# FFN stage: order and guards of the SyncE feature-stack traffic, and pacing of the ScalarE layer-norm pass

A Trainium2 kernel in raw Bass, reviewed for correctness before it was run.

## The reference

~~~python
import numpy as np
import jax
import jax.numpy as jnp
def _softmax(x, axis=-1):
    return jax.nn.softmax(x, axis=axis)
def _gelu(x):
    return jax.nn.gelu(x, approximate=True)
def _silu(x):
    return jax.nn.silu(x)
def _sigmoid(x):
    return jax.nn.sigmoid(x)
def _layernorm(x, axis=-1, eps=1e-05):
    m = jnp.mean(x, axis=axis, keepdims=True)
    v = jnp.var(x, axis=axis, keepdims=True)
    return (x - m) / jnp.sqrt(v + eps)
def _scatter_add(tgt, idx, src, axis=0):
    return tgt.at[idx].add(src)
def _segment_sum(src, seg, n):
    return jax.ops.segment_sum(src, seg, n)
kernel_name = 'mk_hybrid_d1_jaxref_r8_db9910'
def setup_inputs(seed: int=0):
    np.random.seed(seed)
    _w = jnp.asarray
    def _L0_attn_a_setup():
        import jax, jax.numpy as jnp
        import numpy as np
        D_MODEL = 256
        NUM_HEADS = 16
        DK = D_MODEL // NUM_HEADS
        key = jax.random.key(seed)
        kx, kq, kk, kv, ko = jax.random.split(key, 5)
        s = 1.0 / np.sqrt(D_MODEL)
        return {'x': jax.random.normal(kx, (4, 256, D_MODEL), dtype=jnp.float32), 'Wq': jax.random.normal(kq, (D_MODEL, D_MODEL), dtype=jnp.float32) * s, 'Wk': jax.random.normal(kk, (D_MODEL, D_MODEL), dtype=jnp.float32) * s, 'Wv': jax.random.normal(kv, (D_MODEL, D_MODEL), dtype=jnp.float32) * s, 'Wo': jax.random.normal(ko, (D_MODEL, D_MODEL), dtype=jnp.float32) * s}
    _L0_attn_a_in = _L0_attn_a_setup()
    def _L0_attn_b_setup():
        import jax, jax.numpy as jnp
        import numpy as np
        B, L, H, NH = (2, 256, 256, 16)
        K = H // NH
        EPS = 1e-05
        SCALE = K ** (-0.5)
        def _gla(q, k, v, g):
            def step(S, xs):
                q_t, k_t, v_t, g_t = xs
                S = jnp.exp(g_t)[:, :, None] * S + k_t[:, :, None] * v_t[:, None, :]
                o_t = jnp.einsum('bk,bkv->bv', q_t, S)
                return (S, o_t)
            S0 = jnp.zeros((q.shape[0], q.shape[2], v.shape[2]), dtype=q.dtype)
            xs = (jnp.swapaxes(q, 0, 1), jnp.swapaxes(k, 0, 1), jnp.swapaxes(v, 0, 1), jnp.swapaxes(g, 0, 1))
            _, o = jax.lax.scan(step, S0, xs)
            return jnp.swapaxes(o, 0, 1)
        key = jax.random.key(seed)
        k0, k1, k2, k3, k4 = jax.random.split(key, 5)
        std = 0.02
        return {'hidden_states': jax.random.normal(k0, (B, L, H), dtype=jnp.float32), 'Wq': jax.random.normal(k1, (K, H), dtype=jnp.float32) * std, 'Wk': jax.random.normal(k2, (K, H), dtype=jnp.float32) * std, 'Wog': jax.random.normal(k3, (H, H), dtype=jnp.float32) * std, 'Wig': jax.random.normal(k4, (H, H), dtype=jnp.float32) * std, 'g_weight': jnp.ones((H,), dtype=jnp.float32)}
    _L0_attn_b_in = _L0_attn_b_setup()
    def _L0_ffn_setup():
        import jax, jax.numpy as jnp
        import numpy as np
        HIDDEN = 256
        INTER = 1024
        COMPRESSION = 128.9
        def _n_ctrl(out_size, in_size):
            return max(16, int(out_size * in_size / COMPRESSION))
        def _catmull_rom_grid(n_ctrl, n_samples):
            t = np.linspace(0.0, n_ctrl - 1.0, n_samples, dtype=np.float64)
            i = np.clip(np.floor(t).astype(np.int64), 0, n_ctrl - 2)
            f = (t - i).astype(np.float32)
            idx = np.stack([np.clip(i + k, 0, n_ctrl - 1) for k in (-1, 0, 1, 2)], axis=0)
            return (jnp.asarray(idx.astype(np.int32)), jnp.asarray(f))
        def spline_reconstruct(control_points, out_size, in_size):
            n = out_size * in_size
            idx, f = _catmull_rom_grid(control_points.shape[0], n)
            p0, p1, p2, p3 = (control_points[idx[0]], control_points[idx[1]], control_points[idx[2]], control_points[idx[3]])
            f2 = f * f
            f3 = f2 * f
            w = 0.5 * (2.0 * p1 + (p2 - p0) * f + (2.0 * p0 - 5.0 * p1 + 4.0 * p2 - p3) * f2 + (3.0 * p1 - p0 - 3.0 * p2 + p3) * f3)
            return w.reshape(out_size, in_size)
        key = jax.random.key(seed)
        k0, k1, k2, k3 = jax.random.split(key, 4)
        hidden_states = jax.random.normal(k0, (4, 256, HIDDEN), dtype=jnp.float32)
        gate_cp = jax.random.normal(k1, (_n_ctrl(INTER, HIDDEN),), dtype=jnp.float32) * 0.02
        up_cp = jax.random.normal(k2, (_n_ctrl(INTER, HIDDEN),), dtype=jnp.float32) * 0.02
        down_cp = jax.random.normal(k3, (_n_ctrl(HIDDEN, INTER),), dtype=jnp.float32) * 0.02
        return {'hidden_states': hidden_states, 'gate_cp': gate_cp, 'up_cp': up_cp, 'down_cp': down_cp}
    _L0_ffn_in = _L0_ffn_setup()
    _d = {'L0_attn_a_x': _L0_attn_a_in['x'], 'L0_attn_a_Wq': _L0_attn_a_in['Wq'], 'L0_attn_a_Wk': _L0_attn_a_in['Wk'], 'L0_attn_a_Wv': _L0_attn_a_in['Wv'], 'L0_attn_a_Wo': _L0_attn_a_in['Wo'], 'L0_attn_b_Wq': _L0_attn_b_in['Wq'], 'L0_attn_b_Wk': _L0_attn_b_in['Wk'], 'L0_attn_b_Wog': _L0_attn_b_in['Wog'], 'L0_attn_b_Wig': _L0_attn_b_in['Wig'], 'L0_attn_b_g_weight': _L0_attn_b_in['g_weight'], 'L0_ffn_gate_cp': _L0_ffn_in['gate_cp'], 'L0_ffn_up_cp': _L0_ffn_in['up_cp'], 'L0_ffn_down_cp': _L0_ffn_in['down_cp']}
    _x0 = _d['L0_attn_a_x']
    _d['L0_attn_a_x'] = jax.random.normal(jax.random.fold_in(jax.random.key(seed), 1), (16, 256, 256), dtype=_x0.dtype)
    del _x0
    return _d
def reference(L0_attn_a_x, L0_attn_a_Wq, L0_attn_a_Wk, L0_attn_a_Wv, L0_attn_a_Wo, L0_attn_b_Wq, L0_attn_b_Wk, L0_attn_b_Wog, L0_attn_b_Wig, L0_attn_b_g_weight, L0_ffn_gate_cp, L0_ffn_up_cp, L0_ffn_down_cp):
    def _L0_attn_a_ref(x, Wq, Wk, Wv, Wo):
        import jax, jax.numpy as jnp
        import numpy as np
        D_MODEL = 256
        NUM_HEADS = 16
        DK = D_MODEL // NUM_HEADS
        B, S, D = x.shape
        H, dk = (NUM_HEADS, DK)
        q = (x @ Wq.T).reshape(B, S, H, dk).transpose(0, 2, 1, 3)
        k = (x @ Wk.T).reshape(B, S, H, dk).transpose(0, 2, 1, 3)
        v = (x @ Wv.T).reshape(B, S, H, dk).transpose(0, 2, 1, 3)
        scores = jnp.einsum('bhqd,bhkd->bhqk', q, k) / jnp.sqrt(jnp.float32(dk))
        causal = jnp.tril(jnp.ones((S, S), dtype=bool))
        scores = jnp.where(causal, scores, jnp.finfo(scores.dtype).min)
        probs = jax.nn.softmax(scores, axis=-1)
        attn = jnp.einsum('bhqk,bhkd->bhqd', probs, v)
        attn = attn.transpose(0, 2, 1, 3).reshape(B, S, D)
        return attn @ Wo.T
    def _L0_attn_b_ref(hidden_states, Wq, Wk, Wog, Wig, g_weight):
        import jax, jax.numpy as jnp
        import numpy as np
        B, L, H, NH = (2, 256, 256, 16)
        K = H // NH
        EPS = 1e-05
        SCALE = K ** (-0.5)
        def _gla(q, k, v, g):
            def step(S, xs):
                q_t, k_t, v_t, g_t = xs
                S = jnp.exp(g_t)[:, :, None] * S + k_t[:, :, None] * v_t[:, None, :]
                o_t = jnp.einsum('bk,bkv->bv', q_t, S)
                return (S, o_t)
            S0 = jnp.zeros((q.shape[0], q.shape[2], v.shape[2]), dtype=q.dtype)
            xs = (jnp.swapaxes(q, 0, 1), jnp.swapaxes(k, 0, 1), jnp.swapaxes(v, 0, 1), jnp.swapaxes(g, 0, 1))
            _, o = jax.lax.scan(step, S0, xs)
            return jnp.swapaxes(o, 0, 1)
        x = hidden_states
        q = x @ Wq.T
        k_sig = jax.nn.sigmoid(x @ Wk.T)
        q = jax.nn.silu(q) * SCALE
        gf = jax.nn.log_sigmoid(-k_sig)
        o = _gla(q, k_sig, x, gf)
        go = o @ Wog.T + x @ Wig.T
        rms = o * jax.lax.rsqrt(jnp.mean(o * o, axis=-1, keepdims=True) + EPS) * g_weight
        return rms * go * jax.nn.sigmoid(go)
    def _L0_ffn_ref(hidden_states, gate_cp, up_cp, down_cp):
        import jax, jax.numpy as jnp
        import numpy as np
        HIDDEN = 256
        INTER = 1024
        COMPRESSION = 128.9
        def _n_ctrl(out_size, in_size):
            return max(16, int(out_size * in_size / COMPRESSION))
        def _catmull_rom_grid(n_ctrl, n_samples):
            t = np.linspace(0.0, n_ctrl - 1.0, n_samples, dtype=np.float64)
            i = np.clip(np.floor(t).astype(np.int64), 0, n_ctrl - 2)
            f = (t - i).astype(np.float32)
            idx = np.stack([np.clip(i + k, 0, n_ctrl - 1) for k in (-1, 0, 1, 2)], axis=0)
            return (jnp.asarray(idx.astype(np.int32)), jnp.asarray(f))
        def spline_reconstruct(control_points, out_size, in_size):
            n = out_size * in_size
            idx, f = _catmull_rom_grid(control_points.shape[0], n)
            p0, p1, p2, p3 = (control_points[idx[0]], control_points[idx[1]], control_points[idx[2]], control_points[idx[3]])
            f2 = f * f
            f3 = f2 * f
            w = 0.5 * (2.0 * p1 + (p2 - p0) * f + (2.0 * p0 - 5.0 * p1 + 4.0 * p2 - p3) * f2 + (3.0 * p1 - p0 - 3.0 * p2 + p3) * f3)
            return w.reshape(out_size, in_size)
        gate_w = spline_reconstruct(gate_cp, INTER, HIDDEN)
        up_w = spline_reconstruct(up_cp, INTER, HIDDEN)
        down_w = spline_reconstruct(down_cp, HIDDEN, INTER)
        gate = jnp.einsum('bsh,ih->bsi', hidden_states, gate_w)
        up = jnp.einsum('bsh,ih->bsi', hidden_states, up_w)
        inter = jax.nn.silu(gate) * up
        return jnp.einsum('bsi,hi->bsh', inter, down_w)
    x = L0_attn_a_x
    x = x + _L0_attn_a_ref(_layernorm(x, axis=-1), L0_attn_a_Wq, L0_attn_a_Wk, L0_attn_a_Wv, L0_attn_a_Wo)
    x = x + _L0_ffn_ref(_layernorm(x, axis=-1), L0_ffn_gate_cp, L0_ffn_up_cp, L0_ffn_down_cp)
    x = x + _L0_attn_b_ref(_layernorm(x, axis=-1), L0_attn_b_Wq, L0_attn_b_Wk, L0_attn_b_Wog, L0_attn_b_Wig, L0_attn_b_g_weight)
    x = x + _L0_ffn_ref(_layernorm(x, axis=-1), L0_ffn_gate_cp, L0_ffn_up_cp, L0_ffn_down_cp)
    return x
_drawn_inputs = setup_inputs
def setup_inputs(seed=0):
    import zlib
    import numpy as np
    out = dict(_drawn_inputs(seed))
    spreads = {'L0_attn_b_g_weight': (1.0, 0.2)}
    factors = {'L0_attn_b_Wog': 2.934}
    for name, (base, spread) in spreads.items():
        noise = np.random.default_rng([zlib.crc32(name.encode()), seed]).standard_normal(out[name].shape)
        drawn = base * np.exp(spread * noise) if base else spread * noise
        out[name] = jnp.asarray(drawn.astype(out[name].dtype))
    for name, factor in factors.items():
        out[name] = (out[name] * factor).astype(out[name].dtype)
    return out
~~~

## The kernel before

This version passed the check below.

Parts that the change does not touch are left out, as marked.

~~~python
from contextlib import ExitStack
import numpy as np
import concourse.bass as bass
from concourse import mybir
ACT = mybir.ActivationFunctionType
ALU = mybir.AluOpType
AX = mybir.AxisListType
F32 = mybir.dt.float32
F32R = mybir.dt.float32r
BF16 = mybir.dt.bfloat16
P = 128
B = 16
S = 256
D = 256
NT = B * S // P
TB = S // P
CT = D // P
H = 16
DK = D // H
HH = 8
NP = H // 2
EPS = 1e-5
NEG = -3.0e38
INTER = 1024
MT = INTER // P
N_CTRL = 2033
WIN = 6
FRONT = 2
BACK = 3
N_CP = FRONT + N_CTRL + BACK
NF = 42
NFX = 3 * NF
NB = 14
FSTEP = P + 1
FROWS = 3 * FSTEP
KG = 16
GROUPS = (0, 16, 32, 64, 96)
CROSS = 48
NEAR = (64, 96)
GR = 112
AM = 3 * P
GROW = 2.0 ** 60
BIG = 3.0e38
LEAD = 2
LAG = 4
BEHIND = 3
WDN = D + 4
HALF = 64
K_S = 3 * DK
K_ST = K_S + 2
PR = HH // 2
# ... lines 52 to 113 left out
def build(nc, x, a_wq, a_wk, a_wv, a_wo, b_wq, b_wk, b_wog, b_wig, g_weight, cpw_in, psi_in, feat_in, mom_in,
          starts, out):
    outer = ExitStack()
    with outer:
        def sb(name, shape, dt, where=outer):
            return where.enter_context(nc.sbuf_tensor(name, shape, dt))
        sems = {}
        def sem(name):
            sems[name] = outer.enter_context(nc.semaphore(name))
            return sems[name]
        bank = [outer.enter_context(nc.psum_tensor(f"bank{n}", [P, 512], F32)) for n in range(4)]
        pair_a = outer.enter_context(nc.psum_tensor("pair_a", [P, 2, 512], F32))
        pair_b = outer.enter_context(nc.psum_tensor("pair_b", [P, 2, 512], F32))
# ... lines 127 to 129 left out
        X = sb("X", [P, NT, D], F32)
# ... lines 131 to 167 left out
        with ExitStack() as at:
# ... lines 169 to 180 left out
            V = sb("V", [P, 2, TB, H, 32], F32, at)
# ... lines 182 to 220 left out
        wdx = nc.dram_tensor("wdx", [INTER + 1, D], F32, kind="Internal").ap()
        fx = nc.dram_tensor("fx", [2, 3 * FROWS + P, 2 * S], F32, kind="Internal").ap()
# ... lines 223 to 262 left out
        N_STACK = 6
# ... lines 264 to 268 left out
        def ffn_semaphores():
# ... lines 270 to 281 left out
            f.xT, f.mp = own("xT", CT), own("mp", 1)
            f.gp, f.upp, f.dp = own("gp", MT), own("upp", MT), own("dp", MT + 1)
            f.pe = [f.xT, f.mp, f.gp, f.upp, f.dp]
            f.xw, f.mw, f.ld = own("xw", 64), own("mw", 32), own("ld", 16 * MT)
            f.sp = [f.xw, f.mw, f.ld]
# ... lines 287 to 329 left out
        PAIRS = B // 2
        READY = (4, 7, 10)
# ... lines 332 to 342 left out
            return run
        def run_gla(eng, period):
            period(0, 0, prev=False, prev2=False)
            period(1, 1, prev2=False)
            for n in range(2, B - 3):
                period(n, n % 2)
            period(B - 3, 1, nxt3=False)
            period(B - 2, 0, nxt3=False, nxt2=False)
            period(B - 1, 1, nxt3=False, nxt2=False, nxt=False)
            period(B, 0, nxt3=False, nxt2=False, nxt=False, cur=False)
        def rms_of(n):
            return rms if n < B - 1 else gx1
        def gate_of(n):
            return gact_o if n < B - 1 else gx0
        def out_bank(u, q):
            return ((bank_o, bank_y)[q][:, :], pair_b[:, q, :])[1 - u]
        block = outer.enter_context(nc.Block())
        @block.sync
        def _(sp):
            sp.dma_start(X[:, 0:TB, :], x_t[:, 0:TB, :]).then_inc(s_x[0], 16)
            for n, w in enumerate((a_wq, a_wk, a_wv, a_wo, b_wog, b_wig)):
                sp.dma_start(wnat[:, n], w.rearrange("(o p) c -> p o c", p=P)).then_inc(s_w, 16)
            for n, w in enumerate((b_wq, b_wk)):
                sp.dma_start(bnat[:, n, :], w).then_inc(s_w, 16)
            sp.dma_start(X[:, TB:2 * TB, :], x_t[:, TB:2 * TB, :]).then_inc(s_x[1], 16)
            sp.dma_start(cpw[:, :, :, :].rearrange("p w m k -> p (w m k)"), cpw_in).then_inc(s_cp, 16)
            sp.dma_start(flat[:, 14 * D:14 * D + MT * NF * WIN], psi_in).then_inc(s_cp, 16)
            sp.dma_start(X[:, 2 * TB:4 * TB, :], x_t[:, 2 * TB:4 * TB, :]).then_inc(s_x[2], 16)
            lead(sp, a_stk + a_md + f_.sp)
            sp.dma_start(mom[:, :, :], mom_in).then_inc(s_mom, 16)
            def stack_half(b, u, h, after_use=True):
                sp.wait_ge(a_qkh, upto(a_qkh, b, h + 1))
                sp.sem_inc(passed_sp, 1)
                sp.wait_ge(a_qkl, upto(a_qkl, b, h + 1))
                sp.sem_inc(passed_sp, 1)
                if after_use:
                    sp.wait_ge(a_stp, upto(a_stp, b - 2, 4 * h + 4))
                for a in range(2):
                    src = slice(HALF * a, HALF * a + HALF)
                    for r in range(3):
                        rows = slice(HALF * a + DK * r, HALF * a + DK * r + DK)
                        slots = slice(2 * r, 2 * r + 2) if r < 2 else slice(0, 4, 3)
                        sp.dma_start(stack[rows, u, h].bitcast(F32),
                                     stage[src, h, slots, :].bitcast(F32)).then_inc(a_stk[h], 16)
            def max_rows(b, u, h):
                sp.wait_ge(a_ml, upto(a_ml, b, h + 1))
                for a in range(2):
                    for n in range(2):
                        row = HALF * a + K_S + n
                        sp.dma_start(stack[row:row + 1, u, h, :, 0, :].bitcast(F32),
                                     mrow[PR * a:PR * a + PR, h, n, :].bitcast(F32)).then_inc(a_md[h], 16)
            for b in range(2):
                for h in range(2):
                    if not h:
                        sp.wait_ge(s_stack, 2 * b + 2)
                    if b and h:
                        max_rows(0, 0, 0)
                    stack_half(b, b, h, False)
            sp.wait_ge(s_c, 12)
            sp.dma_start(feat.rearrange("p r c -> p (r c)"), feat_in).then_inc(s_feat, 16)
            def store_down():
                sp.wait_ge(s_wdn, 5)
                sp.dma_start(wdx[0:INTER].rearrange("(n p) d -> p n d", p=P),
                             wdn[:, :, :, 0:D].rearrange("p q h d -> p (q h) d")).then_inc(s_wdx, 16)
                sp.dma_start(wdx[INTER:INTER + 1], wdn[0:1, 0, 0, 0:D]).then_inc(s_wdx, 16)
            def load_down(groups):
                sp.wait_ge(s_wdx, 32)
                for k in groups:
                    sp.dma_start(wd_lo[8 * k:8 * k + 8, :, :].bitcast(F32),
                                 wdx[64 * k + 1:64 * k + 65].rearrange("(m j) d -> j m d", j=8)).then_inc(s_wd, 16)
            def period(b, j, u, prev=True, nxt=True, nxt2=True, nxt3=True):
                if not isinstance(b, int) or b < B - 4:
                    ahead = bass.ds(TB * (b + 4), TB)
                    sp.dma_start(X[:, ahead, :], x_t[:, ahead, :]).then_inc(s_x[3], 16)
                max_rows(b, u, 1)
                if nxt2:
                    stack_half(b + 2, u, 0)
                if nxt and not nxt2:
                    load_down(range(KG // 2))
                if nxt:
                    max_rows(b + 1, 1 - u, 0)
                if nxt2:
                    stack_half(b + 2, u, 1)
                if isinstance(b, int) and b == 1:
                    store_down()
                    sp.wait_ge(s_zero, 1)
                    for half in range(2):
                        sp.dma_start(copies[half, :, D, :].rearrange("v (p k) -> v p k", k=32),
                                     zeros[48 * half:48 * half + 48, :]).then_inc(s_zeros, 16)
                if nxt and not nxt2:
                    f1_write_x(0, 0)
                    f1_write_moments(0, 0)
                    load_down(range(KG // 2, KG))
            copies = fx[:, 0:3 * FROWS, :].rearrange("u (v q) t -> u v q t", q=FROWS)
            def ffn(base, store, first):
                def write(u, slot, at, n, landed):
                    sp.dma_start(copies[u, 0:2, at:at + n, :].rearrange("v p t -> p v t"),
                                 fs[0:n, :, slot, :].bitcast(F32)).then_inc(landed, 16)
                    sp.dma_start(copies[u, 2, at:at + n, :], fs[0:n, 0, slot, :].bitcast(F32)).then_inc(landed, 16)
                def write_x(g, u):
                    sp.wait_ge(f_.xl, upto(f_.xl, base + g, CT))
                    sp.wait_ge(f_.ld, upto(f_.ld, base + g - 2, 16 * MT))
                    for c in range(CT):
                        write(u, c, P * c, P, f_.xw)
                def write_moments(g, u):
                    sp.wait_ge(f_.ml, upto(f_.ml, base + g, 1))
                    write(u, CT, 2 + 2 * FSTEP, P - 2, f_.mw)
                def read(g, u):
                    sp.wait_ge(f_.xw, upto(f_.xw, base + g, 64))
                    sp.wait_ge(f_.mw, upto(f_.mw, base + g, 32))
                    sp.wait_ge(f_.upp, upto(f_.upp, base + g - 1, 1))
                    for m in range(MT):
                        at = 2 + KG * m
                        rows = fx[u, at:at + 9 * FSTEP, :].rearrange("(r q) t -> r q t", q=FSTEP)[:, 0:NB, :]
                        sp.dma_start(stk[0:NFX, u, m, :].bitcast(F32), rows).then_inc(f_.ld, 16)
                def period(g, u, prev=True, nxt=True, nxt2=True, nxt3=True):
                    if nxt2 and prev:
                        write_x(g + 2, u)
                    if nxt:
                        read(g + 1, 1 - u)
                    if prev:
                        store(g - 1)
                    else:
                        first()
                    if nxt2:
                        write_moments(g + 2, u)
                return write_x, write_moments, read, run_pairs(period)
            def store(g):
                sp.wait_ge(f_.res, upto(f_.res, g + PAIRS, 2))
                sp.dma_start(out_t[:, bass.ds(2 * TB * g, 2 * TB), :],
                             X[:, bass.ds(2 * TB * g, 2 * TB), :]).then_inc(s_out, 16)
            def load_gla_constants():
                sp.wait_ge(a_res, upto(a_res, B - 1, 1))
                sp.dma_start(gw_row[:, :], g_weight.rearrange("(o c) -> o c", o=1).to_broadcast([P, D])
                             ).then_inc(s_gload, 16)
                sp.dma_start(win[:, :, :], starts).then_inc(s_gload, 16)
            f1_write_x, f1_write_moments, f1_read, run_f1 = ffn(0, lambda g: None, load_gla_constants)
            f2_write_x, f2_write_moments, f2_read, run_f2 = ffn(PAIRS, store, lambda: None)
            run_periods(sp, period)
            f1_write_x(1, 1)
            sp.wait_ge(s_zeros, 32)
            sp.wait_ge(a_stp, upto(a_stp, B - 2, NP))
            f1_read(0, 0)
            f1_write_moments(1, 1)
            f1_write_x(2, 0)
            sp.wait_ge(a_stp, upto(a_stp, B - 1, NP))
            run_f1(sp)
            f2_write_x(0, 0)
            f2_write_moments(0, 0)
            f2_read(0, 0)
            f2_write_x(1, 1)
            f2_write_moments(1, 1)
            f2_write_x(2, 0)
            run_f2(sp)
            for h in range(2):
                sp.wait_ge(f_.res, upto(f_.res, 2 * PAIRS - 1, h + 1))
                tok = slice(TB * (B - 2 + h), TB * (B - 1 + h))
                sp.dma_start(out_t[:, tok, :], X[:, tok, :]).then_inc(s_out, 16)
            sp.wait_ge(s_out, 16 * (PAIRS + 1))
        @block.gpsimd
        def _(pool):
            pool.memset(ident[:, :], 0.0).then_inc(s_ident, 1)
            pool.wait_ge(s_ident, 1)
            pool.affine_select(out=ident[:, :], in_=ident[:, :], compare_op=ALU.not_equal, fill=1.0, base=0,
                               pattern=[[-1, P]], channel_multiplier=1).then_inc(s_ident, 1)
            lead(pool, by_pool + f_.pool + g_.pool)
            pool.memset(causal_neg[:, :, :, :], 0.0).then_inc(s_const, 1)
            pool.memset(half_neg[:, :], -0.5).then_inc(s_const, 1)
            pool.memset(quarter[:, :], 0.25).then_inc(s_const, 1)
            pool.memset(V[:, :, :, :, DK:DK + 1], 1.0).then_inc(s_const, 1)
            pool.memset(V[:, :, :, :, DK + 1:32], 0.0).then_inc(s_const, 1)
            pool.wait_ge(s_const, 5)
            for n in range(2):
                i = pool.affine_select(out=causal_neg[:, n], in_=causal_neg[:, n], compare_op=ALU.is_ge,
                                       fill=NEG, base=HALF * n, pattern=[[-HALF, 2], [1, P]],
                                       channel_multiplier=-1)
            i.then_inc(s_const, 1)
            pool.wait_ge(s_ident, 2)
            pool.tensor_copy(ident16[:, :], ident[:, :]).then_inc(s_const, 1)
            pool.memset(zeros[:, :], 0.0).then_inc(s_zero, 1)
            def rstd(b, u):
                pool.wait_ge(a_ve, upto(a_ve, b, 1))
                pool.tensor_tensor(rs[:, u, :], ve[:, u, :], half_neg[:, 0:TB], ALU.pow).then_inc(a_rs, 1)
            def mask(b, p):
                pool.wait_ge(a_e, upto(a_e, b, p + 1))
                pool.sem_inc(passed_pool, 1)
                diag = prob[:, p % 4, :, 0:2 * P].rearrange("p h (t q) -> p h t q", t=2)
                pool.affine_select(out=diag, in_=diag, compare_op=ALU.is_ge, fill=0.0, base=0,
                                   pattern=[[0, 2], [0, 2], [1, P]], channel_multiplier=-1).then_inc(a_pm, 1)
            def factors(w):
                done = 4 * w
                pool.wait_ge(s_cp, 32)
                pool.wait_ge(s_prep_ps, 7)
                if w:
                    pool.wait_ge(s_c, done)
                pool.tensor_tensor(prod, psi, cpw[:, w].rearrange("p m (o k) -> p m o k", o=1)
                                   .to_broadcast([P, MT, NF, WIN]), ALU.mult).then_inc(s_c, 1)
                pool.wait_ge(s_c, done + 1)
                pool.tensor_tensor(prod[:, :, :, 0:3], prod[:, :, :, 0:3], prod[:, :, :, 3:6], ALU.add).then_inc(s_c, 1)
                pool.wait_ge(s_c, done + 2)
                pool.tensor_tensor(prod[:, :, :, 0], prod[:, :, :, 0], prod[:, :, :, 1], ALU.add).then_inc(s_c, 1)
                pool.wait_ge(s_c, done + 3)
                dst = cx[:, w, :, 0].bitcast(F32) if w < 2 else cd[:, :, :]
                pool.tensor_tensor(dst, prod[:, :, :, 0], prod[:, :, :, 2], ALU.add).then_inc(s_c, 1)
            def low_factors(w):
                pool.wait_ge(s_ch, w + 1)
                pool.tensor_tensor(cx[:, w, :, 2], cx[:, w, :, 0].bitcast(F32), cx[:, w, :, 1].bitcast(F32),
                                   ALU.subtract).then_inc(s_c, 1)
            rstd(0, 0)
            rstd(1, 1)
            pool.wait_ge(a_xn, upto(a_xn, 1, 2))
            for w in range(3):
                factors(w)
            for w in range(2):
                low_factors(w)
            rstd(2, 0)
            pool.wait_ge(s_prep_lo, 7)
            def period(b, j, u, prev=True, nxt=True, nxt2=True, nxt3=True):
                for p in range(NP):
                    mask(b, p)
                    if p == 4 and nxt3:
                        rstd(b + 3, 1 - u)
                    if p == 4 and nxt2 and not nxt3:
                        f1_rstd(0)
                    if p == 5 and nxt and not nxt2:
                        f1_rstd(1)
                    if p == 2 and not nxt:
                        f1_rstd(2)
            def ffn(base):
                def rstd4(g):
# ... lines 573 to 637 left out
        def _(pe):
# ... lines 639 to 890 left out
            def ffn(base, ahead, tail, first):
# ... lines 892 to 916 left out
                def period(g, u, prev=True, nxt=True, nxt2=True, nxt3=True):
                    for m in range(MT):
# ... lines 919 to 924 left out
                        pe.matmul(pair_b[:, m % 2, :], cst[:, 1, m, :], stk[0:NFX, u, m, :], start=True,
                                  stop=True).then_inc(f_.upp, 1)
                        if not prev:
                            first(m)
# ... lines 929 to 1069 left out
        def _(act):
# ... lines 1071 to 1094 left out
            def copy_v(b, u):
                act.wait_ge(a_vp, upto(a_vp, b, 1))
                act.wait_ge(a_pv, upto(a_pv, b - 2, NP))
                act.activation(V[:, u, :, :, 0:DK], bank_y[:, :].rearrange("p (t h w) -> p t h w", t=TB, h=H),
                               ACT.Copy).then_inc(a_v, 1)
            def exps(b, p):
                act.wait_ge(a_stp, upto(a_stp, b, p + 1))
                act.wait_ge(a_pv, upto(a_pv, b, p - 3))
                act.activation(prob[:, p % 4], pair_a[:, :, P:4 * P], ACT.Exp,
                               scale=DK ** -0.5).then_inc(a_e, 1)
            def copy_o(b, h):
                act.wait_ge(a_pv, upto(a_pv, b, 4 * h + 4))
                act.wait_ge(a_ot, upto(a_ot, b - 1, h + 1))
                act.activation(oT[:, h], bank_o[:, :].rearrange("p (g t) -> p g t", g=2),
                               ACT.Copy).then_inc(a_o, 1)
            def copy_att(b):
                act.wait_ge(a_atT, upto(a_atT, b, 1))
                act.wait_ge(a_y, upto(a_y, b - 1, 1))
                act.activation(attT_hi[:, :, :], bank_t[:, :].rearrange("p (c t) -> p c t", c=CT),
                               ACT.Copy).then_inc(a_ath, 1)
            def high_factors(w):
                act.wait_ge(s_c, 4 * w + 4)
                act.activation(cx[:, w, :, 1], cx[:, w, :, 0].bitcast(F32), ACT.Copy).then_inc(s_ch, 1)
            def store_factors(n):
                w, half = divmod(n, 2)
                act.wait_ge(s_ct, n + 1)
                act.activation(cst[:, w, 4 * half:4 * half + 4, :],
                               bank_y[0:NFX, :].rearrange("p (m k) -> p m k", m=4), ACT.Copy).then_inc(s_ce, 1)
            def store_down(half):
                act.wait_ge(s_ct, 5 + half)
                act.activation(cdT[:, 4 * half:4 * half + 4, :],
                               bank_p[0:NF, :].rearrange("p (m k) -> p m k", m=4), ACT.Copy).then_inc(s_ce, 1)
            def spread_rows(n):
                half, c = divmod(n, 2)
                blocks = slice(4 * half, 4 * half + 4)
                act.wait_ge(s_ct, 7 + n)
                src = (bank_p, bank_y)[c][:, :].rearrange("p (m k j) -> p m k j", m=4, j=8)
                for s in range(2):
                    dst = wdn[:, 1:4, c, 0:D].rearrange("p q (k m s) -> p m k q s", m=MT, s=2)
                    act.activation(dst[:, blocks, :, :, s], src[:, :, :, 4 * s:4 * s + 3], ACT.Copy)
                dst = wdn[:, 0, c, 1:D + 1].rearrange("p (k m s) -> p m k s", m=MT, s=2)
                act.activation(dst[:, blocks], src[:, :, :, 3::4], ACT.Copy).then_inc(s_wdn, 1)
                if n == 3:
                    act.wait_ge(s_wdn, 4)
                    act.activation(wdn[:, 0, :, 0:1], wdn[:, 0, :, D:D + 1], ACT.Copy).then_inc(s_wdn, 1)
            def high_down(n):
                act.wait_ge(s_wd, 256)
                rows = slice(2 * n, 2 * n + 2)
                act.activation(wd_hi[:, rows, :], wd_lo[:, rows, :].bitcast(F32), ACT.Copy).then_inc(s_wdh, 1)
            act.wait_ge(s_const, 5)
            for b in range(2):
                copy_xT(b, b, False)
                copy_qk(b, 0, b > 0)
                copy_qk(b, 1, b > 0)
                if b == 0:
                    copy_v(0, 0)
                if b == 1:
                    high_factors(0)
                    high_factors(1)
            def period(b, j, u, prev=True, nxt=True, nxt2=True, nxt3=True):
                for p in range(NP):
                    exps(b, p)
                    if isinstance(b, int) and b == 0:
                        if p < 4:
                            store_factors(p)
                        if p > 5:
                            store_down(p - 6)
                    if isinstance(b, int) and b == 1 and p < 2:
                        spread_rows(2 * p)
                        spread_rows(2 * p + 1)
                    if isinstance(b, int) and b == 1 and p == 4:
                        act.wait_ge(s_mom, 16)
                        act.activation(mom_hi[:, :, :], mom[:, :, :], ACT.Copy).then_inc(s_momh, 1)
                    if p == 7 and nxt2 and not nxt3:
                        f1_normalise(0)
                    if nxt and not nxt2:
                        if p in (2, 3):
                            f1_high_x(0, p - 2, (bank_t, bank_p)[p - 2])
                        if p == 5:
                            f1_high_moments(0, bank_p)
                        if p == 6:
                            f1_normalise(1)
                    if not nxt:
                        if p in (1, 7):
                            for c in range(CT):
                                f1_high_x(1 + p // 4, c, pair_b[:, c, :])
                        if p == 3:
                            f1_high_moments(1, pair_b[:, 0, :])
                        if p == 4:
                            f1_normalise(2)
                        if p in (2, 4, 6, 7):
                            high_down((p - 1) // 2)
                    if p == 0:
                        if prev:
                            copy_o(b - 1, 1)
                    if p == 2 and nxt2:
                        copy_xT(b + 2, u)
                    if p == 3:
                        if nxt2:
                            copy_qk(b + 2, 0)
                        if prev:
                            copy_att(b - 1)
                    if p == 4:
                        copy_o(b, 0)
                        if nxt:
                            copy_v(b + 1, 1 - u)
                    if p == 5 and nxt2:
                        copy_qk(b + 2, 1)
            attention = period
            def ffn(base, ahead, tail, first):
                def normalise4(g):
                    act.wait_ge(f_.mr, upto(f_.mr, base + g, 1))
                    act.wait_ge(f_.xT, upto(f_.xT, base + g - 1, CT))
                    act.sem_inc(passed_act, 1)
                    for t in range(2 * TB):
                        act.activation(xr[:, t, :], X[:, bass.ds(2 * TB * g + t, 1), :], ACT.Identity,
                                       bias=fnmr[:, t:t + 1], scale=frs[:, t:t + 1]).then_inc(f_.xn, 1)
                def high_x(g, c, src):
                    act.wait_ge(f_.xT, upto(f_.xT, base + g, c + 1))
                    act.wait_ge(f_.xw, upto(f_.xw, base + g - 1, 64))
                    act.activation(fs[:, 0, c, :], src[:, :], ACT.Copy).then_inc(f_.xh, 1)
                def high_moments(g, src):
                    act.wait_ge(f_.mp, upto(f_.mp, base + g, 1))
                    act.wait_ge(f_.mw, upto(f_.mw, base + g - 1, 32))
                    act.activation(fs[:, 0, CT, :], src[:, :], ACT.Copy).then_inc(f_.mh, 1)
                def silu(g, m):
                    act.wait_ge(f_.gp, upto(f_.gp, base + g, m + 1))
                    act.wait_ge(f_.up, upto(f_.up, base + g, m - 1))
                    act.activation(gact[:, m % 2, :], pair_a[:, m % 2, :], ACT.Silu).then_inc(f_.si, 1)
                def high_inner(g, m):
                    act.wait_ge(f_.up, upto(f_.up, base + g, m + 1))
                    if m < LAG:
                        act.wait_ge(f_.dp, upto(f_.dp, base + g - 1, m + 1 + MT - LAG + (m == LAG - 1)))
                    else:
                        act.wait_ge(f_.dp, upto(f_.dp, base + g, m + 1 - LAG))
                    act.activation(in_hi[:, m % LAG, :], inter[:, m % 2, :], ACT.Copy).then_inc(f_.ih, 1)
                def period(g, u, prev=True, nxt=True, nxt2=True, nxt3=True):
                    for m in range(MT):
                        if not prev:
                            first(m)
                        if m or prev:
                            high_inner(g if m else g - 1, (m - 1) % MT)
                        silu(g, m)
                        if m == BEHIND and nxt2:
                            high_moments(g + 2, bank_t)
                        if m == 5 and nxt3:
                            normalise4(g + 3)
                        if m == MT - 1 and nxt3:
                            high_x(g + 3, 0, bank_t)
                            high_x(g + 3, 1, bank_p)
                        if nxt and not nxt2:
                            ahead(m)
                        if not nxt:
                            tail(m)
                def run():
                    run_pairs(period)(act)
                    high_inner(PAIRS - 1, MT - 1)
                return normalise4, high_x, high_moments, run
            def g_high_turned(n, u, src=bank_t):
                act.wait_ge(g_.xT, upto(g_.xT, n, 1))
                act.wait_ge(g_.gi, upto(g_.gi, n - 2, 1))
                act.activation(gT_hi[:, u], src[:, :].rearrange("p (c t) -> p c t", c=CT),
                               ACT.Copy).then_inc(g_.xh, 1)
            def g_high_x(n, u):
                act.wait_ge(g_.xn, upto(g_.xn, n, 2))
                act.wait_ge(g_.o, upto(g_.o, n - 2, 2))
                act.activation(val[:, u, :, 0:D], gx[u], ACT.Copy).then_inc(g_.gh, 1)
            def g_norm(n, u):
                act.wait_ge(g_.mr, upto(g_.mr, n, 1))
                act.wait_ge(g_.xT, upto(g_.xT, n - 2, 1))
                act.wait_ge(g_.gh, upto(g_.gh, n - 2, 1))
                act.sem_inc(passed_act, 1)
                for t in range(TB):
                    act.activation(gx[u][:, t, :], X[:, bass.ds(TB * n + t, 1), :], ACT.Identity,
                                   bias=nmr[:, u, t:t + 1], scale=rs[:, u, t:t + 1]).then_inc(g_.xn, 1)
            def g_activate(n, u):
                g_project_used(n, u)
                g_decay_tanh(n, u)
                g_decays(n, u)
            def g_project_used(n, u):
                act.wait_ge(g_.qk, upto(g_.qk, n, 1))
                act.wait_ge(g_.kd, upto(g_.kd, n - 2, 1))
                act.activation(kt, bank_p[0:GR, S:2 * S], ACT.Tanh, scale=0.5).then_inc(g_.kt, 1)
                act.activation(qs[:, u], bank_p[0:GR, 0:S], ACT.Silu).then_inc(g_.qs, 1)
            def g_decay_tanh(n, u):
                act.wait_ge(g_.kt, upto(g_.kt, n, 1))
                act.activation(dt, kt, ACT.Tanh, bias=quarter[0:GR, :], scale=0.25).then_inc(g_.dt, 1)
                act.activation(ks[:, u], kt, ACT.Copy, bias=0.5 * KG ** -0.5, scale=0.5 * KG ** -0.5).then_inc(g_.ks, 1)
            def g_decays(n, u):
                act.wait_ge(g_.dt, upto(g_.dt, n, 1))
                for rows, cut in (((0, 32), P), ((32, CROSS), 0), ((NEAR[0], GR), 64)):
                    to, of = dec[rows[0]:rows[1], u], dt[rows[0]:rows[1]]
                    if cut:
                        to, of = (v.rearrange("p (w s) -> p w s", s=cut)[:, :, 1:] for v in (to, of))
                    i = act.activation(to, of, ACT.Copy, bias=0.5, scale=-0.5)
                i.then_inc(g_.de, 1)
            def g_high_values(n, u):
                act.wait_ge(g_.xw, upto(g_.xw, n, 1))
                act.wait_ge(g_.o, upto(g_.o, n - 2, 2))
                act.activation(val[:, u, :, D:2 * D], pair_a[:, 1, :].rearrange("p (t c) -> p t c", t=TB),
                               ACT.Copy).then_inc(g_.wh, 1)
            def g_squares(n, u):
                act.wait_ge(g_.vs, upto(g_.vs, n - 1, 1))
                for q in range(TB):
                    act.wait_ge(g_.o, upto(g_.o, n, q + 1))
                    if q:
                        act.wait_ge(g_.sq, upto(g_.sq, n, 1))
                    else:
                        act.wait_ge(g_.sq, upto(g_.sq, n - 1, 2))
                    act.activation(junk[:, :], out_bank(u, q)[:, 0:D], ACT.Square,
                                   accum_out=ssq[:, q:q + 1]).then_inc(g_.sq, 1)
            def g_gate(n, u):
                if n < B - 1:
                    act.wait_ge(g_.mu, upto(g_.mu, n - 1, 2))
                for q in range(TB):
                    i = act.activation(gate_of(n)[:, q, :], out_bank(u, q)[:, D:2 * D], ACT.Silu)
                i.then_inc(g_.gs, 1)
            def g_normalise(n, u):
                act.wait_ge(g_.rr, upto(g_.rr, n, 1))
                if n < B - 1:
                    act.wait_ge(g_.res, upto(g_.res, n - 1, 1))
                for q in range(TB):
                    act.activation(rms_of(n)[:, q, :], out_bank(u, q)[:, 0:D], ACT.Copy,
                                   scale=rr[:, q:q + 1]).then_inc(g_.rm, 1)
            def gla():
                g_high_values(0, 0)
                def period(n, u, prev2=True, prev=True, cur=True, nxt=True, nxt2=True, nxt3=True):
                    for c in range(CT):
                        if group(n, 4 + c) is not None:
                            f2_high_x(group(n, 4 + c), c, bank_t)
                    if group(n, 6) is not None and cur:
                        f2_high_moments(group(n, 6), bank_t)
                    if prev2:
                        g_normalise(n - 2, u)
                    if nxt2 and prev:
                        g_norm(n + 2, u)
                    if group(n, 3) is not None:
                        f2_normalise(group(n, 3))
                    if prev:
                        g_squares(n - 1, 1 - u)
                    if nxt2:
                        g_high_turned(n + 2, u)
                    if prev and cur:
                        g_gate(n - 1, 1 - u)
                    if nxt:
                        g_high_x(n + 1, 1 - u)
                        g_activate(n + 1, 1 - u)
                        g_high_values(n + 1, 1 - u)
                run_gla(act, period)
            def last_output(m):
                if m == 1:
                    g_gate(B - 1, 1)
                    g_normalise(B - 1, 1)
            def gla_start(m):
                if m == 2:
                    g_norm(0, 0)
                if m == 3:
# ... lines 1352 to 1379 left out
        def _(dve):
# ... lines 1381 to 1560 left out
            def ffn(base, ahead, tail, first):
# ... lines 1562 to 1585 left out
                def gated(g, m):
                    dve.wait_ge(f_.upp, upto(f_.upp, base + g, m + 1))
                    dve.wait_ge(f_.si, upto(f_.si, base + g, m + 1))
                    dve.wait_ge(f_.ih, upto(f_.ih, base + g, m - 1))
# ... lines 1590 to 1744 left out
def kernel(**inputs):
# ... lines 1746 to 1764 left out
    args = [nc.dram_tensor(n, a.shape, mybir.dt.from_np(a.dtype), kind="ExternalInput").ap()
            for n, a in arrays.items()]
    result = nc.dram_tensor("result", (B, S, D), F32, kind="ExternalOutput").ap()
# ... lines 1768 to 1770 left out
~~~

## The change

The change starts the load of the next pair's stacked features earlier in each FFN period. The load goes ahead of the `write_x` of the pair after it, and of the up-projection matmuls it waits only for the last one that used the same half of `stk`. On ScalarE the four-tile normalisation is split into two tiles after step 4 and two after step 5, so that it holds up the SiLU stream less. The arithmetic stays the same.

~~~diff
--- before.py
+++ after.py
@@ -449,18 +449,18 @@
                     write(u, CT, 2 + 2 * FSTEP, P - 2, f_.mw)
                 def read(g, u):
                     sp.wait_ge(f_.xw, upto(f_.xw, base + g, 64))
                     sp.wait_ge(f_.mw, upto(f_.mw, base + g, 32))
-                    sp.wait_ge(f_.upp, upto(f_.upp, base + g - 1, 1))
+                    sp.wait_ge(f_.upp, upto(f_.upp, base + g - 2, MT))
                     for m in range(MT):
                         at = 2 + KG * m
                         rows = fx[u, at:at + 9 * FSTEP, :].rearrange("(r q) t -> r q t", q=FSTEP)[:, 0:NB, :]
                         sp.dma_start(stk[0:NFX, u, m, :].bitcast(F32), rows).then_inc(f_.ld, 16)
                 def period(g, u, prev=True, nxt=True, nxt2=True, nxt3=True):
+                    if nxt:
+                        read(g + 1, 1 - u)
                     if nxt2 and prev:
                         write_x(g + 2, u)
-                    if nxt:
-                        read(g + 1, 1 - u)
                     if prev:
                         store(g - 1)
                     else:
                         first()
@@ -1201,13 +1201,13 @@
                     if p == 5 and nxt2:
                         copy_qk(b + 2, 1)
             attention = period
             def ffn(base, ahead, tail, first):
-                def normalise4(g):
+                def normalise4(g, tiles=range(2 * TB)):
                     act.wait_ge(f_.mr, upto(f_.mr, base + g, 1))
                     act.wait_ge(f_.xT, upto(f_.xT, base + g - 1, CT))
                     act.sem_inc(passed_act, 1)
-                    for t in range(2 * TB):
+                    for t in tiles:
                         act.activation(xr[:, t, :], X[:, bass.ds(2 * TB * g + t, 1), :], ACT.Identity,
                                        bias=fnmr[:, t:t + 1], scale=frs[:, t:t + 1]).then_inc(f_.xn, 1)
                 def high_x(g, c, src):
                     act.wait_ge(f_.xT, upto(f_.xT, base + g, c + 1))
@@ -1236,10 +1236,10 @@
                             high_inner(g if m else g - 1, (m - 1) % MT)
                         silu(g, m)
                         if m == BEHIND and nxt2:
                             high_moments(g + 2, bank_t)
-                        if m == 5 and nxt3:
-                            normalise4(g + 3)
+                        if m in (4, 5) and nxt3:
+                            normalise4(g + 3, range(TB * (m - 4), TB * (m - 3)))
                         if m == MT - 1 and nxt3:
                             high_x(g + 3, 0, bank_t)
                             high_x(g + 3, 1, bank_p)
                         if nxt and not nxt2:
~~~

## The check

The check is the build for the chip, then a run in the instruction-level simulator with its race detector on. The run must end, and the outputs must be finite and agree with the reference within bounds. The ways it can end:

A. it passes
B. a data race: two accesses to the same memory (SBUF, PSUM or DRAM) that nothing orders, a PSUM bank conflict among them
C. a semaphore race: a wait that different increments can meet, or an increment or clear that is not ordered with a wait and can change what the wait sees
D. deadlock or hang: instructions wait on each other for ever, whether the build finds the cycle, the simulator stops, or the run times out
E. NaN or inf turns up in an output or on the way
F. wrong values: finite, but they differ from the reference by more than the check allows
G. a read of memory that was never written or still holds another tile's data, or an access out of bounds
H. the build refuses the kernel: no space, an operand or instruction that the hardware rules do not allow, or a check of the builder such as low-precision accumulation
I. the chip stops the program with an error

## The review, before the run

**1. `f_.ld`, the count behind `read` (least trust).** `read(g)` issues eight DMAs, each adding 16 to the single semaphore `f_.ld`, so 128 per pair. SyncE waits for it in `write_x`: `sp.wait_ge(f_.ld, upto(f_.ld, base + g - 2, 16 * MT))`. TensorE must also wait for it before it reads `stk`; those lines are not shown.

Before the change, two things kept the batches of pair g and pair g+1 apart.
- `write_x(g + 2, u)` ran first and waited for all 128 of pair g.
- `read(g + 1)` waited for `upto(f_.upp, base + g, 1)`. That is the first up matmul of pair g, which reads `stk[0:NFX, u, m, :]`, so TensorE had already passed its wait on pair g's load.

After the change both are gone at the point of issue. `read(g + 1)` waits for `xw` of g+1, `mw` of g+1 and all MT up matmuls of pair g-1.

Trace FFN1:
- `f1_read(0, 0)` is closed by `f1_write_x(2, 0)`, which waits for `ld` of pair 0. Period 0 may therefore issue `read(1)` safely.
- Period 0 has `prev=False`, so no `write_x` follows.
- Period 1 issues `read(2, 0)` after `upp` of pair 0 reaches 8. `xw` of 2 was issued before the run. `mw` of 2 depends on `ml`, `mh` and `mp`. None of these names `ld` of pair 1.

Sixteen DMAs, 256 counts, can then be outstanding on `f_.ld`. TensorE's wait for pair 1's 128 can be met by, say, seven DMAs of pair 1 and one of pair 2. The `write_x(3)` that follows on SyncE has the same fault, because it waits for pair 1's total after `read(2)` has been issued. If that wait passes early, it no longer shows that the load has finished reading `fx[1]` before it is overwritten. Periods 2 to 6 and FFN2 repeat the pattern.

From period 2 on, `xw` of g+1 belongs to DMAs issued after `read(g)`, but that is not a wait on `f_.ld`. The Trainium skill's page "DMA: Bandwidth & Descriptors" says completion is not FIFO per issuing engine, and warns that two in-flight DMAs sharing a semaphore can fill each other's count. The sibling semaphores are guarded: `high_x` waits for `xw` of g-1 and `high_moments` for `mw` of g-1. A TensorE wait for the next pair's load placed before the last up matmul, in the omitted lines, would restore the order.

**2. `stk` reuse.** `read(g+1)` writes half 1-u, last read by pair g-1. With gate m ahead of up m on TensorE, `upp` of g-1 at MT is the exact bound. It is one count below the old wait. For pairs 0 and 1 the two-group `lead` satisfies it. Safe as a data guard.

**3. `stk` against the attention stack.** The `a_stp` waits before `f1_read(0, 0)` and before `run_f1` are unchanged. Safe.

**4. SyncE order.** `read(g+1)` needs only work issued in earlier periods, so moving it ahead of `write_x(g+2)` adds no cycle.

**5. Normalisation split.** `range(TB * (m - 4), TB * (m - 3))` gives tiles 0,1 and then 2,3. `f_.xn` still gains four per pair and the other callers use the default. Both halves wait for the same `mr` and `xT` totals, and `xr` is still guarded by the transposes of the pair before.

**6. Earlier wait for `mr`.** ScalarE now needs `mr` of g+3 before `silu(g, 5)`. If it could be made only after VectorE's `gated(g, 5)`, the engines would deadlock. That placement is in omitted code, so a small risk stays.

**7. `passed_act`.** It rises twice per period instead of once. No shown line waits on it.

**8. Numerics, shapes, space.** No operand, dtype, bank or allocation changes. Timing would usually land pair g long before pair g+1, so values would probably agree; the ordering check is what is at stake.

Chances: A 20, B 8, C 61, D 6, E 1, F 2, G 1, H 1, I 0.

Forecast: C

## The result

The version failed with a semaphore race.

~~~text
SemaphoreRace: PE (I-11924) waits for semaphore $193 f_ld >= 512, which can be met by SP (I-469) (incremented it to 400), SP (I-470) (incremented it to 416), SP (I-471) (incremented it to 432), SP (I-472) (incremented it to 448), SP (I-473) (incremented it to 464), SP (I-474) (incremented it to 480), SP (I-475) (incremented it to 496), SP (I-476) (incremented it to 512) and also by SP (I-470) (incremented it to 416), SP (I-471) (incremented it to 432), SP (I-472) (incremented it to 448), SP (I-473) (incremented it to 464), SP (I-474) (incremented it to 480), SP (I-475) (incremented it to 496), SP (I-476) (incremented it to 512), SP (I-509) (incremented it to 528): on hardware the wait may pass after either.
~~~

## The repair

A later version passed the same check. Against the failing version:

~~~diff
--- before.py
+++ after.py
@@ -445,18 +445,19 @@
                     for c in range(CT):
                         write(u, c, P * c, P, f_.xw)
                 def write_moments(g, u):
                     sp.wait_ge(f_.ml, upto(f_.ml, base + g, 1))
                     write(u, CT, 2 + 2 * FSTEP, P - 2, f_.mw)
                 def read(g, u):
                     sp.wait_ge(f_.xw, upto(f_.xw, base + g, 64))
                     sp.wait_ge(f_.mw, upto(f_.mw, base + g, 32))
                     sp.wait_ge(f_.upp, upto(f_.upp, base + g - 2, MT))
+                    sp.wait_ge(f_.ld, upto(f_.ld, base + g - 1, 16 * MT))
                     for m in range(MT):
                         at = 2 + KG * m
                         rows = fx[u, at:at + 9 * FSTEP, :].rearrange("(r q) t -> r q t", q=FSTEP)[:, 0:NB, :]
                         sp.dma_start(stk[0:NFX, u, m, :].bitcast(F32), rows).then_inc(f_.ld, 16)
                 def period(g, u, prev=True, nxt=True, nxt2=True, nxt3=True):
                     if nxt:
                         read(g + 1, 1 - u)
                     if nxt2 and prev:
                         write_x(g + 2, u)
~~~

## Why

**The fault.** `read` issues MT = 8 DMAs per pair, each with `.then_inc(f_.ld, 16)`, so one pair's batch adds 128 to a single semaphore. TensorE waits for a batch total before it uses `stk`. That total proves a batch has landed only if no DMA of the next batch can add to `f_.ld` while the first batch is in flight.

**What kept the batches apart before.** `read(g + 1)` had two guards.
- Where `write_x(g + 2)` ran, it came first and waited `upto(f_.ld, base + g, 16 * MT)`.
- `read(g + 1)` also waited `upto(f_.upp, base + g, 1)`, the first up matmul of pair g. That matmul reads pair g's `stk` half, so it follows TensorE's wait for pair g's load. The exact line of that wait is left out.

The change moved `read` ahead of `write_x` and replaced the second wait by `upto(f_.upp, base + g - 2, MT)`, with g here being the pair read. For `read(g + 1)` this means all eight up matmuls of pair g-1. That is one count lower than before, and it is enough to free the `stk` half. But it says nothing of pair g's load. The `xw` and `mw` waits count writes into `fx`, not loads out of it.

**The message.** 512 is 4 × 128, a batch total. The increments to 400, 416, … 512 are the eight DMAs of the batch that ends there, since 384 + 16 = 400. The increment to 528 is the first DMA of the next batch. The second list drops I-469 and adds I-509: seven DMAs of the awaited batch and one of the next also reach the count. The wait can therefore pass with one DMA of its own batch still outstanding.

If `lead` pre-counts two groups, as `LEAD = 2` and the `g - 2` arguments suggest, 256 is the starting value and 512 is pair 1 of the first FFN. The body of `lead` is left out, so the pair number is an inference. The batch arithmetic does not need it.

**The repair.** One line removes the fault: `sp.wait_ge(f_.ld, upto(f_.ld, base + g - 1, 16 * MT))` before the loop of DMAs. SyncE now issues a batch only after the previous one has landed in full. At most one batch is ever outstanding on `f_.ld`, so a batch total can be met only by all eight of its own DMAs. This orders the transfers themselves, so it is a cure and not a silencing of the check. The version with it passed.

The same line also covers the `write_x` that follows on SyncE. Its wait for pair g's total is already met in full when `read(g + 1)` has been issued. In the failing version that wait was ambiguous too, though the message names only the TensorE wait.

For every pair after the first, the new wait depends only on DMAs that SyncE has already issued.

**Left in place.** The repair leaves the new order of `read` and `write_x`, the `upp` count and the split of `normalise4` as they were. With batches kept apart by another wait, the lower `upp` count was therefore acceptable to the check.

**Not settled.** Restoring the old `upp` wait while keeping the new order would probably also pass, at the price of a later start; not run. No timing is shown, so the evidence does not say whether the early load was worth having.

## On a chip

The Trainium skill's page "DMA: Bandwidth & Descriptors" says that two DMAs in flight on one semaphore can fill each other's count, and reports stale partitions seen on trn2. Whether that could happen here, so that TensorE multiplies a `stk` chunk that has not fully landed, is not settled: before its DMAs, `read(g + 1)` waits for the full `mw` count of DMAs issued after `read(g)` on the same queue. No chip run is shown; the earlier batch is issued about a period ahead, so by the code's order the window may seldom open, if at all.

## The review in hindsight

The review named the fault, the semaphore and the letter. The deciding step was to ask what the two removed orderings had been proving besides the freedom of the buffer: that `write_x` "ran first and waited for all 128 of pair g", and that the old `upp` wait showed "TensorE had already passed its wait on pair g's load". It then went through the remaining waits of `read` and found that "None of these names `ld` of pair 1".

Its example, "seven DMAs of pair 1 and one of pair 2", has the form of the tool's second list, which drops one increment of the batch and adds the one to 528. The pair numbers agree with the message if `lead` pre-counts two groups.

It also kept two questions apart that are easily merged. It called the new `upp` wait "Safe as a data guard" for `stk`, one count below the old one, and still judged the counting on `f_.ld` unsafe. The repair bears this out, since it keeps that `upp` wait and adds only an `f_.ld` wait. The condition it left open on this point, an earlier TensorE wait in the omitted lines, was stated as such, and the run shows that no such wait closed the race.

## What to carry to other kernels

When a load is issued earlier or its guard is loosened, list everything the old wait implied: it may have freed the buffer and also shown that the previous batch on the same semaphore had landed. For each semaphore fed by several DMAs, work out how many batches can be outstanding at the time of each wait. If two can, the wait for the earlier batch's total can be met by a mixture; wait for the earlier batch's full count before issuing the next, or, as the Trainium skill's page "DMA: Bandwidth & Descriptors" advises, give each in-flight slot its own semaphore.
